# A change to a kernel

A Trainium2 kernel in raw Bass. Each change is traced through the code before it is run; then its result is given, and at the end why.

## The inputs

From the reference program:

~~~python
kernel_name = 'mk_xattn_ffn_d4_seqx_r4_22c72f'
~~~

The reference program's inputs, by name, type and shape:

~~~text
x: float32 [8, 256, 256]
ctx_768: float32 [8, 256, 192]
mask_BxS2_bf1: bool [8, 256]
L0_xattn_Wq: float32 [256, 256]
L0_xattn_Wk: float32 [192, 256]
L0_xattn_Wv: float32 [192, 256]
L0_xattn_Wo: float32 [256, 256]
L0_ffn_Wr: float32 [256, 8]
L0_ffn_W1: float32 [8, 256, 1024]
L0_ffn_W2: float32 [8, 1024, 256]
L1_xattn_Wv: float32 [128, 256]
L1_xattn_bv: float32 [128]
L1_xattn_Wt: float32 [128, 192]
L1_xattn_bt: float32 [128]
L1_ffn_wqkv: float32 [2, 256, 1536]
L1_ffn_q_scale: float32 [2, 64]
L1_ffn_k_scale: float32 [2, 64]
L1_ffn_wo: float32 [2, 512, 256]
L1_ffn_ln_g: float32 [2, 256]
L1_ffn_ln_b: float32 [2, 256]
L1_ffn_w1: float32 [2, 256, 1364]
L1_ffn_b1: float32 [2, 1364]
L1_ffn_w2: float32 [2, 682, 256]
L1_ffn_b2: float32 [2, 256]
L2_xattn_Wq: float32 [256, 256]
L2_xattn_bq: float32 [256]
L2_xattn_Wk: float32 [192, 256]
L2_xattn_bk: float32 [256]
L2_xattn_Wv: float32 [192, 256]
L2_xattn_bv: float32 [256]
L2_xattn_Wo: float32 [256, 256]
L2_xattn_bo: float32 [256]
L2_xattn_scale: float32 [1]
L2_ffn_Wg: float32 [256, 8]
L2_ffn_W1: float32 [8, 256, 1024]
L2_ffn_b1: float32 [8, 1024]
L2_ffn_W2: float32 [8, 1024, 256]
L2_ffn_b2: float32 [8, 256]
L2_ffn_Ws1: float32 [256, 1024]
L2_ffn_bs1: float32 [1024]
L2_ffn_Ws2: float32 [1024, 256]
L2_ffn_bs2: float32 [256]
L3_xattn_Wq: float32 [256, 256]
L3_xattn_Wk: float32 [192, 256]
L3_xattn_Wv: float32 [192, 256]
L3_xattn_Wo: float32 [256, 256]
L3_xattn_bo: float32 [256]
L3_ffn_router_weight: float32 [16, 256]
L3_ffn_router_bias: float32 [16]
L3_ffn_w_gate: float32 [16, 128, 256]
L3_ffn_w_up: float32 [16, 128, 256]
L3_ffn_w_down: float32 [16, 256, 128]
~~~

## The kernel

This version passes the check below. Parts that the changes do not touch are left out, as marked.

~~~python
from contextlib import ExitStack
import numpy as np
import concourse.bass as bass
from concourse import mybir
F32 = mybir.dt.float32
BF16 = mybir.dt.bfloat16
F32R = mybir.dt.float32r
U8, U32, I32 = mybir.dt.uint8, mybir.dt.uint32, mybir.dt.int32
ALU = mybir.AluOpType
ACT = mybir.ActivationFunctionType
AX_X = mybir.AxisListType.X
ds = bass.ds
P = 128
B, S, D = 8, 256, 256
T = B * S
NT = T // P
KD = D // P
DC = 192
KC = [P, DC - P]
GROUP = 512
NG = T // GROUP
TPG = GROUP // P
EPS = 1e-5
HUGE = 1e30
HEADS, HD, SLOT = 16, 16, 32
# ... lines 26 to 28 left out
SLOT_ROWS = -(-(2 * T // P + E - 1) // 8) * 8 * P
E3, I3, NGRP3, TOPG3, TOPK3, SCALED3 = 16, 128, 4, 2, 4, 2.5
HSIM = 128
DEPTH, LH, LD, WIN = 2, 8, 64, 128
INNER = LH * LD
HID = int(D * 4 * 2 / 3)
HC_FF = -(-HID // P)
HPAD = HC_FF * P
# ... lines 37 to 51 left out
        self.sem, self.base = sem, base
    def __call__(self, n):
        return self.sem, self.base + n
    def spent(self, n):
        self.base += n
class Steps:
    def __init__(self, count, i=0, per=0):
        self.count, self.at, self.n = count, i * per, 0
    def mark(self, ins):
        self.n += 1
        return ins.then_inc(self.count.sem, 1)
    def settle(self, eng):
        eng.wait_ge(*self.count(self.at + self.n))
    def link(self, eng, ins):
        self.mark(ins)
        self.settle(eng)
class Core:
    def __init__(self, nc, ctx, dram):
        self.nc, self.ctx, self.dram, self.counts, self.tensors = nc, ctx, dram, {}, 0
        for names, base in ((SIGNALS, START), (DMA_SIGNALS, 0)):
            for name in names:
                self.counts[name] = Signal(ctx.enter_context(nc.semaphore(name)), base)
        self.x = self.sb("x_res", [P, NT, D])
        self.xT = self.sb("xn_T", [P, KD, T])
        self.xn = self.sb("xn_tok", [P, NT, D])
        self.ctxT = self.sb("ctx_T", [P, 2, T])
        self.eye = self.sb("eye", [P, 3 * P])
        self.ident = self.eye[:, P:2 * P]
        self.stats = self.sb("x_stats", [P, NT, 2, 3])
        self.ones = self.sb("ones", [P, P])
        self.half = self.sb("pow_half", [P, 2, P])
        self.zero = self.sb("zero", [P, 1, D])
        self.ps = ctx.enter_context(nc.psum_tensor("ps", [P, 8, 512], F32))
    def sb(self, name, shape, dt=F32, ctx=None):
        self.tensors += 1
# ... lines 87 to 92 stand in the diff
        def raise_signals(eng, quarter):
            for name in SIGNALS[quarter::4]:
# ... lines 95 to 97 left out
        def _(dve):
            raise_signals(dve, 0)
        @block.tensor
        def _(pe):
            raise_signals(pe, 1)
        @block.scalar
        def _(act):
            raise_signals(act, 2)
        @block.gpsimd
        def _(pool):
            raise_signals(pool, 3)
            nc.gpsimd.memset(c.ones[:], 1.0).then_inc(set_up.sem, 1)
            nc.gpsimd.memset(c.half[:, 0], 0.5).then_inc(set_up.sem, 1)
            nc.gpsimd.memset(c.half[:, 1], -0.5).then_inc(set_up.sem, 1)
            nc.gpsimd.memset(c.zero[:], 0.0).then_inc(set_up.sem, 1)
            pool.sem_inc(set_up.sem, START)
            pool.wait_ge(*set_up(4))
# ... lines 115 to 119 left out
        def _(sp):
            sp.dma_start(c.dram["out"], c.x[:]).then_inc(stored.sem, 16)
            sp.wait_ge(*stored(16))
    stored.spent(16)
NORM_GROUPS = ((0, 4), (4, NT))
def tile_stats(c, t):
    tile = c.x[:, t] if isinstance(t, int) else c.x[:, ds(t, 1)].squeeze(1)
    stats = c.stats[:, t] if isinstance(t, int) else c.stats[:, ds(t, 1)].squeeze(1)
    return c.nc.vector.bn_stats(stats.rearrange("p a b -> p (a b)"), tile)
# ... lines 129 to 135 left out
        diff, scaled, both, square = self.diff[at], self.scaled[at], self.sum[at], self.square[at]
# ... lines 137 to 142 left out
def norm_phase(c, transposed=True, fetch=None):
    nc, ctx = c.nc, ExitStack()
    stepped, variance, powered = c.sig("dve_step"), c.sig("variance"), c.sig("powered")
    normed, turned, put = c.sig("normed"), c.sig("turned"), c.sig("xT_put")
    RING = 4
    count = [0]
    with ctx:
        def sb(name, shape):
            return c.sb("ln_" + name, shape, ctx=ctx)
        rstd, var = sb("rstd", [P, NT]), sb("var", [P, NT])
        moments = Moments(c, sb, [P, NT])
        block = ctx.enter_context(nc.Block(no_gpsimd_drain=True))
        @block.vector
        def _(dve):
            step = Steps(stepped)
            for lo, hi in NORM_GROUPS:
                st, at = c.stats[:, lo:hi], (slice(None), slice(lo, hi))
# ... lines 160 to 170 left out
        def _(pool):
            for n, (lo, hi) in enumerate(NORM_GROUPS):
                pool.wait_ge(*variance(n + 1))
                nc.gpsimd.tensor_tensor(rstd[:, lo:hi], var[:, lo:hi], c.half[:, 1, lo:hi], ALU.pow
                                        ).then_inc(powered.sem, 1)
            pool.wait_ge(*powered(len(NORM_GROUPS)))
        if fetch:
            @block.sync
            def _(sp):
                fetch(sp)
# ... lines 181 to 186 stand in the diff
                    pe.wait_ge(*normed(t + 1))
                    for k in range(KD):
# ... lines 189 to 194 stand in the diff
                    act.wait_ge(*turned(t + 1))
                    nc.scalar.copy(c.xT[:, :, t * P:(t + 1) * P],
                                   c.ps[:, t % RING, 0:D].rearrange("p (k t) -> p k t", k=KD)).then_inc(put.sem, 1)
    stepped.spent(count[0])
    for sgn, n in ((variance, len(NORM_GROUPS)), (powered, len(NORM_GROUPS)), (normed, NT)):
        sgn.spent(n)
# ... lines 201 to 203 left out
def shifted_norm_phase(c, z, zstats, w_in, affine, fetch):
    nc, ctx = c.nc, ExitStack()
# ... lines 206 to 209 left out
    normed, turned, put = c.sig("normed"), c.sig("turned"), c.sig("xT_put")
    RING, H = 4, D // 2
    S_BANK, R_BANK, F_BANK = 5, 6, 5
    count = [0]
    with ctx:
        def sb(name, shape):
            return c.sb("sn_" + name, shape, ctx=ctx)
        half, var = sb("half", [P, 2, NT, 2]), sb("var", [P, NT])
# ... lines 218 to 220 left out
        block = ctx.enter_context(nc.Block(no_gpsimd_drain=True))
        @block.vector
        def _(dve):
# ... lines 224 to 230 left out
            at = (slice(None), slice(None))
# ... lines 232 to 251 left out
        def _(pool):
            for n, (lo, hi) in enumerate(NORM_GROUPS):
                pool.wait_ge(*variance(n + 1))
                nc.gpsimd.tensor_tensor(mr[:, 1, lo:hi], var[:, lo:hi], c.half[:, 1, lo:hi], ALU.pow
                                        ).then_inc(powered.sem, 1)
            pool.wait_ge(*powered(len(NORM_GROUPS)))
        @block.sync
        def _(sp):
            fetch(sp)
        @block.tensor
# ... lines 262 to 267 stand in the diff
            nc.tensor.matmul(to, down, by_pair[:, :, :, :, 1], start=True, stop=False)
# ... lines 269 to 274 stand in the diff
                pe.wait_ge(*powered(n + 1))
                nc.tensor.matmul(out[:, :, lo:hi], raise_, rows[:, :, lo:hi], start=True, stop=False)
                nc.tensor.matmul(out[:, :, lo:hi, 0], wrap_up, rows[0:32, :, lo:hi, 1], start=False, stop=True
                                 ).then_inc(raised.sem, 1)
            for t in range(NT):
                if t >= RING:
                    pe.wait_ge(*put(t - RING + 1))
                pe.wait_ge(*normed(t + 1))
                for k in range(KD):
# ... lines 284 to 289 stand in the diff
        @block.scalar
        def _(act):
            act.wait_ge(*w_in(16))
            def put_half(dst, src, k):
                return nc.scalar.activation(dst, src, ACT.Identity, scale=affine[:, 0, k:k + 1], bias=affine[:, 1, k:k + 1])
            for t in range(NT):
# ... lines 296 to 298 left out
                put_half(c.xT[:, 1, t * P + 1:t * P + 1 + n], c.ps[:, t % RING, P:P + n], 1).then_inc(put.sem, 1)
# ... lines 300 to 302 left out
    for sgn, n in ((halves, 1), (shifted, 1), (variance, len(NORM_GROUPS)), (powered, len(NORM_GROUPS)),
                   (raised, len(NORM_GROUPS)), (raised_put, len(NORM_GROUPS)), (normed, NT), (turned, NT), (put, NT),
                   (first_set, 1), (first_made, 1)):
        sgn.spent(n)
def xattn_phase(c, tag, masked=False, scale=0.25, biased=False, scale_in=False):
    nc, ctx, dram = c.nc, ExitStack(), c.dram
# ... lines 309 to 312 left out
    (loaded, mstep, k_proj, k_put, k_rest, q_proj, q_put, q_rest, stepped, variance, powered, normed, turned, x_put, v_proj, v_put, scored, max_put, max_turned, topped, scored_T, exped, weighed, o_put, o_turned, inverted, o_normed, on_turned, on_put, y_done, y_added, bias_added) = (
        c.sig(n) for n in names)
# ... lines 315 to 319 left out
    PAIRS, HALF, CH, HPCH, SLOTS = HEADS // 2, HEADS // 2, 4, 4, 8
# ... lines 321 to 324 left out
    count = [0]
    ROWS_M = 3 * HD + masked
    MAX_AT = ROWS_M
    ROWS_S = ROWS_M + 1
    K_LOADS = 6 + 2 * masked
    with ctx:
        def sb(name, shape, dt=F32):
            return c.sb("xa_" + name, shape, dt, ctx)
# ... lines 333 to 356 left out
        block = ctx.enter_context(nc.Block(no_gpsimd_drain=True))
        S_BANK, M_BANK, O_BANK, Y_BANK, W_BANK = 0, 3, 5, 6, 7
# ... lines 359 to 394 left out
                sp.dma_start(c.ctxT[:, :, lo:hi], dram["ctxT"][:, :, lo:hi]).then_inc(ctx_in[0].sem, 16)
                lo, hi = GROUPS[0]
                sp.dma_start(c.x[:, lo:hi], dram["x"][:, lo:hi]).then_inc(x_in[0].sem, 16)
                sp.dma_start(c.eye[:], dram["ident"]).then_inc(ident_in.sem, 16)
# ... lines 399 to 450 left out
                sp.dma_start(c.ctxT[:, :, lo:hi], dram["ctxT"][:, :, lo:hi]).then_inc(ctx_in[1].sem, 16)
# ... lines 452 to 471 left out
        def _(pe):
# ... lines 473 to 553 left out
            def weigh(b, ch):
                pe.wait_ge(*exped(HEADS * b + HPCH * (ch + 1)))
                pe.wait_ge(*o_put(CH * b + ch))
                if ch == 0:
                    pe.wait_ge(*v_put(b + 1))
# ... lines 559 to 575 left out
            def turn_back(b):
                pe.wait_ge(*o_normed(2 * b + 2))
                pe.wait_ge(*topped(min(2 * b + 5, 2 * B)))
                for k in range(KD):
                    for qt in range(2):
                        ins = nc.tensor.transpose(c.ps[:, Y_BANK, k * S + qt * P:k * S + (qt + 1) * P],
                                                  on[:, qt, k * P:(k + 1) * P], c.ident[:])
                ins.then_inc(on_turned.sem, 1)
            def output(b):
                pe.wait_ge(*on_put(b + 1))
                for qt in range(2):
                    for k in range(KD):
# ... lines 588 to 603 stand in the diff
                if k == 2:
                    pe.wait_ge(*loaded(16 * n_loads))
                    project_values(0)
                elif k == 4:
                    turn_maxima(0, 0)
                elif k == 5:
# ... lines 610 to 615 stand in the diff
                    if k == 0:
                        turn_maxima(b, 1)
# ... lines 618 to 651 left out
        def _(act):
            bank = c.ps[:, W_BANK].rearrange("p (c t) -> p c t", c=KD)
# ... lines 654 to 891 left out
    for sgn in (variance, powered):
# ... lines 893 to 900 left out
        for sgn in (mask_in, ident_in, *ctx_in, *x_in):
# ... lines 902 to 904 left out
    for sgn in (k_sent, q_sent):
# ... lines 906 to 912 left out
    for sgn, n in ((k_proj, 1), (k_put, 1), (k_rest, 1), (q_proj, 1), (q_put, 1), (q_rest, 1),
                   (normed, 1), (turned, 1), (x_put, 1), (v_proj, 1), (v_put, 1), (scored, HEADS),
                   (max_put, HEADS), (max_turned, 2), (topped, 2), (scored_T, HEADS), (exped, HEADS), (weighed, CH),
                   (o_put, CH), (o_turned, 2), (inverted, 2), (o_normed, 2), (on_turned, 1), (on_put, 1), (y_done, 1),
                   (y_added, 1)):
# ... lines 918 to 937 left out
        ins = nc.tensor.transpose(c.ps[:, lg_bank, t * n:(t + 1) * n], lgT[0:n, t * P:(t + 1) * P],
                                  c.ident[0:n, 0:n])
    ins.then_inc(made.sem, 1)
def softmax_router(c, tag, top, weights, slots, rows_back, firsts, passed=None, shared=None):
    nc, ctx = c.nc, ExitStack()
    loaded, made, copied, step_s = c.sig("weights_in"), c.sig("logits"), c.sig("logitsT_put"), c.sig("dve_step")
    shifted, exped, chosen, counted = c.sig("shifted"), c.sig("exped"), c.sig("chosen"), c.sig("counted")
    with ctx:
        def sb(name, shape):
            return c.sb("ro_" + name, shape, F32, ctx)
# ... lines 948 to 952 left out
        before, run = sb("before", [P, 2, NT, E]), sb("run", [P, NT, E])
# ... lines 954 to 956 left out
        count = [0]
        def fetch(sp):
            sp.dma_start(wr[:], c.dram[tag + "wr"]).then_inc(loaded.sem, 16)
            sp.dma_start(upto[:], c.dram["upto"]).then_inc(loaded.sem, 16)
            sp.dma_start(own_row[:], c.dram["own_row"]).then_inc(loaded.sem, 16)
            for dst, name in ((tri, "tri8"), (edges, "tile_edges")):
                sp.dma_start(dst[:], c.dram[name].partition_broadcast(P)).then_inc(loaded.sem, 16)
            if shared:
                shared.fetch(sp)
        norm_phase(c, fetch=fetch)
        block = ctx.enter_context(nc.Block(no_gpsimd_drain=True))
# ... lines 968 to 981 left out
        def _(act):
            for g in range(NG):
                act.wait_ge(*made(g + 1))
                nc.scalar.copy(lgT[0:E, g * GROUP:(g + 1) * GROUP], c.ps[0:E, g % 2, :]).then_inc(copied.sem, 1)
            act.wait_ge(*shifted(1))
            nc.scalar.activation(pr[:].rearrange("p t e -> p (t e)"), v[:].rearrange("p t e -> p (t e)"),
                                 ACT.Exp).then_inc(exped.sem, 1)
            if shared:
                shared.activate(act, 0)
# ... lines 991 to 1066 left out
    for sgn in (shifted, exped, chosen, counted):
# ... lines 1068 to 1070 left out
def dispatch_phase(c, tag, top, slots, passed, xgT, load, shared=None):
    nc, ctx = c.nc, ExitStack()
    PART = 4
# ... lines 1074 to 1076 left out
    turned, put, passing = c.sig("turned"), c.sig("xT_put"), c.sig("dve_step")
    with ctx:
        xg = c.sb("di_rows", [P, 2, PART, D], ctx=ctx)
        block = ctx.enter_context(nc.Block(no_gpsimd_drain=True))
        @block.gpsimd
        def _(pool):
            pool.wait_ge(*zeroed(16 * B))
            for t in range(NT):
                for n in range(top):
                    nc.gpsimd.indirect_dma_start(c.dram["rows_in"], bass.IndirectOffsetOnAxis(slots[:, n, t:t + 1], 0),
                                                 c.xn[:, t], None).then_inc(sent.sem, 16)
            pool.wait_ge(*sent(16 * top * NT))
# ... lines 1089 to 1118 left out
        def _(act):
            if shared:
                with act.Fori(1, NG) as g:
                    shared.activate(act, g)
            with act.Fori(0, parts // 2) as i:
                for s in range(2):
                    act.wait_ge(*turned(2 * i + s + 1))
                    nc.scalar.copy(xgT[:, ds((2 * i + s) * PART, PART)].rearrange("p a k t -> p (a k t)"),
                                   c.ps[:, 6 * s:6 * s + 2].rearrange("p b n -> p (b n)")).then_inc(put.sem, 1)
        @block.vector
        def _(dve):
            if shared:
                with dve.Fori(1, NG) as g:
                    shared.add(dve, g)
            else:
                with dve.Fori(0, NT) as t:
                    xt = c.x[:, ds(t, 1)].squeeze(1)
                    nc.vector.scalar_tensor_tensor(xt, c.xn[:, ds(t, 1)].squeeze(1), passed[:, ds(t, 1)], xt, ALU.mult,
                                                   ALU.add).then_inc(passing.sem, 1)
# ... lines 1138 to 1154 left out
    def fetch(self, sp):
        for dst, name in ((self.w1, "w1s"), (self.w2, "w2s"), (self.b1, "b1s"), (self.b2[:], "b2s")):
            sp.dma_start(dst, self.c.dram["L2f_" + name]).then_inc(self.w_in.sem, 16)
# ... lines 1158 to 1192 left out
    def spent(self):
        self.w_in.spent(64)
        self.h_done.spent(FC * NG)
        self.h_put.spent(FC * NG)
        self.y_done.spent(TPG * NG)
        self.y_added.spent(TPG * NG)
def expert_phases(c, tag):
    nc, ctx, first = c.nc, ExitStack(), tag == "L0f_"
    top = 1 if first else 2
    tiles = tile_count(top)
    loads = 2 if first else 4
    QUART = NT // 4
    w_in, h_done, h_put = [c.sig("even_expert_in"), c.sig("odd_expert_in")], c.sig("h_done"), c.sig("h_put")
    y_done, y_put, summed = c.sig("y_done"), c.sig("y_put"), c.sig("y_added")
    out_stored, back = c.sig("tile_stored"), [c.sig(f"quarter{q}_back") for q in range(4)]
    with ctx:
# ... lines 1209 to 1229 left out
        block = ctx.enter_context(nc.Block(no_gpsimd_drain=True))
# ... lines 1231 to 1233 left out
        def experts(eng, body, after=None, pairs=(0, E // 2)):
# ... lines 1235 to 1243 left out
        def for_spare_tiles(eng, signals):
            used = eng.value_load(firsts[0:1, E:E + 1], min_val=0, max_val=tiles)
            with eng.Fori(used, tiles):
                for sgn, n in signals:
                    eng.wait_ge(*sgn(used * n))
                    eng.sem_inc(sgn.sem, n)
# ... lines 1250 to 1263 left out
        def _(pe):
            def ffn(n, par, pair):
# ... lines 1266 to 1276 left out
                    ins = nc.tensor.matmul(c.ps[:, 4, 0:D], h[:, f], w2[:, par, f], start=(f == 0),
                                           stop=(f == FC - 1))
# ... lines 1279 to 1284 stand in the diff
                for f in range(FC):
                    if not first and f == 0:
                        act.wait_ge(*w_in[par](pair * 16 * loads + 16 * loads))
                    act.wait_ge(*h_done(FC * n + f + 1))
                    nc.scalar.activation(h[:, f], c.ps[:, f % 4, 0:P], ACT.Relu if first else ACT.Silu,
                                         bias=0.0 if first else b1[:, par, f:f + 1]).then_inc(h_put.sem, 1)
            experts(act, activate)
            for_spare_tiles(act, [(h_put, FC)])
        @block.vector
        def _(dve):
# ... lines 1295 to 1305 left out
            for t in range(NT):
                if t % QUART == 0:
                    dve.wait_ge(*back[t // QUART](16 * top * QUART))
                xt = c.x[:, t]
                for n in range(top):
                    got = xgT[:, t].rearrange("p k t -> p (k t)") if n else c.xn[:, t]
                    if n:
                        dve.wait_ge(*summed(top * t + n))
                    nc.vector.scalar_tensor_tensor(xt, got, weights[:, n, t:t + 1], xt, ALU.mult, ALU.add
                                                   ).then_inc(summed.sem, 1)
# ... lines 1316 to 1318 left out
        def _(pool):
            pool.wait_ge(*out_stored(16 * tiles))
            for t in range(NT):
                for n in range(top):
                    got = xgT[:, t].rearrange("p k t -> p (k t)") if n else c.xn[:, t]
                    nc.gpsimd.indirect_dma_start(got, None, c.dram["rows_out"][0:tiles * P],
                                                 bass.IndirectOffsetOnAxis(rows_back[:, n, t:t + 1], 0)
                                                 ).then_inc(back[t // QUART].sem, 16)
            for q in range(4):
                pool.wait_ge(*back[q](16 * top * QUART))
# ... lines 1329 to 1338 left out
def route_groups(dve, nc, step, q, between):
# ... lines 1340 to 1372 left out
    HALF = NT // 2
    shape = [P, HALF, n, n]
    for half in range(2):
        at = slice(half * HALF, (half + 1) * HALF)
# ... lines 1377 to 1395 left out
        def sb(name, shape):
            return c.sb("gr_" + name, shape, F32, ctx)
        n, per = E3, E3 // NGRP3
        self.wr, self.cw = sb("wr", [P, KD, n]), sb("cw", [P, NT, n])
        self.tri4, self.tri16, self.bias = sb("tri4", [P, per, per]), sb("tri16", [P, n, n]), sb("bias", [P, 1, n])
# ... lines 1401 to 1404 left out
def grouped_layer(c):
    nc, ctx = c.nc, ExitStack()
    loaded, made, copied, step_s = c.sig("weights_in"), c.sig("logits"), c.sig("logitsT_put"), c.sig("dve_step")
# ... lines 1408 to 1412 left out
    UP = KD * I3
    WE = 2 * UP + D
    LG_BANK, PARKED, FIRST_JOIN = 7, 3, 4
    count = [0]
    with ctx:
# ... lines 1418 to 1424 left out
        def fetch(sp):
            sp.dma_start(q.wr[:], c.dram["L3f_wr"]).then_inc(loaded.sem, 16)
            sp.dma_start(w[:, 0], c.dram["L3f_w"][0]).then_inc(w_in[0].sem, 16)
            sp.dma_start(q.bias[:], c.dram["L3f_bias"].partition_broadcast(P)).then_inc(loaded.sem, 16)
            sp.dma_start(q.tri4[:], c.dram["tri4"].partition_broadcast(P)).then_inc(loaded.sem, 16)
            sp.dma_start(q.tri16[:], c.dram["tri16"].partition_broadcast(P)).then_inc(loaded.sem, 16)
            sp.dma_start(w[:, 1], c.dram["L3f_w"][1]).then_inc(w_in[1].sem, 16)
        norm_phase(c, fetch=fetch)
        block = ctx.enter_context(nc.Block(no_gpsimd_drain=True))
# ... lines 1434 to 1450 left out
        def _(sp):
            with sp.Fori(0, E3 // 2 - 1) as i:
                for par in range(2):
                    e = 2 * i + par
                    sp.wait_ge(*w_rest(e + 1))
                    sp.dma_start(w[:, par], c.dram["L3f_w"][ds(e + 2, 1)].squeeze(0)).then_inc(w_in[par].sem, 16)
# ... lines 1457 to 1562 left out
        def _(dve):
# ... lines 1564 to 1569 left out
            def expert(e, par, more, parks):
                if parked(e):
                    return
                for g in range(NG):
# ... lines 1574 to 1587 left out
                    if parks:
                        dve.wait_ge(*y_added((n + 1) * TPG))
                        t = n - (FIRST_JOIN if parks == (0, 1) else FIRST_JOIN + 4) * NG
                        xt = c.x[:, ds(t, 1)].squeeze(1)
                        for m, a in enumerate(parks):
                            if m:
                                dve.wait_ge(*joined(2 * t + m))
                            nc.vector.scalar_tensor_tensor(xt, park[a][:, ds(t, 1)].squeeze(1),
                                                           q.cw[:, ds(t, 1), a],
                                                           xt, ALU.mult, ALU.add).then_inc(joined.sem, 1)
# ... lines 1598 to 1612 left out
    for sgn in w_in:
        sgn.spent(16 * E3 // 2)
    for sgn in (w_lead, w_rest):
        sgn.spent(E3)
    for sgn in (h_done, gated, h_put, h_lead, h_rest):
        sgn.spent(NG * E3)
    y_done.spent(TPG * NG * E3)
# ... lines 1620 to 1704 stand in the diff
    names = ("weights_in", "dve_step", "z_staged", "h_turned", "h_put", "qkv_done", "squared", "v_put", "sq_summed",
             "rooted", "lengthed", "q_rotated", "k_rotated", "qk_turned", "qk_put", "pool_step", "dve_pair")
    (loaded, step_s, z_staged, h_turned, h_put, qkv_done, squared, v_put, summed, rooted, lengthed, q_rot, k_rot,
     qk_turned, qk_put, pool_s, pair_s) = (c.sig(n) for n in names)
    HC = INNER // P
    HALF = LD // 2
    with ctx:
        def sb(name, shape):
            return c.sb("lp_" + name, shape, F32, ctx)
# ... lines 1714 to 1716 left out
        sq, ss = sb("sq", [P, 2 * INNER]), sb("ss", [P, 2, 2 * LH])
        root, rn = sb("root", [P, 2, 2 * LH]), sb("rn", [P, 2, 2 * LH])
        block = ctx.enter_context(nc.Block(no_gpsimd_drain=True))
        SETUP = 6
        @block.sync
        def _(sp):
            sp.dma_start(gain[:], dram["L1f_gain"][d].partition_broadcast(P)).then_inc(loaded.sem, 16)
            sp.dma_start(rope[:], dram["rope"]).then_inc(loaded.sem, 16)
            fetch(sp)
# ... lines 1726 to 1756 left out
        def _(pe):
# ... lines 1758 to 1765 left out
            def project(i, tt):
                pe.wait_ge(*h_put(i + 1))
                pe.wait_ge(*lengthed(2 * i + max(tt - 1, 0)) if tt else lengthed(2 * i - 1))
                pe.wait_ge(*v_put(2 * i) if tt else v_put(2 * i - 1))
                for n in range(3):
                    for k in range(KD):
                        ins = nc.tensor.matmul(c.ps[:, 3 * tt + n, :], hs[:, k, tt * P:(tt + 1) * P],
                                               wqkv[:, k, n * INNER:(n + 1) * INNER],
                                               start=(k == 0), stop=(k == KD - 1))
                ins.then_inc(qkv_done.sem, 1)
            def turn_qk(i, tt, rows_put):
                pe.wait_ge(*q_rot(2 * i + tt + 1))
                pe.wait_ge(*k_rot(2 * i + tt + 1))
                for side in range(2):
                    n = 4 * i + 2 * tt + side
                    pe.wait_ge(*qk_put(n - 1))
# ... lines 1782 to 1792 left out
            with pe.Fori(1, B - 1) as i:
                project(i, 0)
                turn_qk(i - 1, 0, i + 1)
                project(i, 1)
                turn_rows(i + 1, qk_put(4 * i - 2))
                turn_qk(i - 1, 1, i + 2)
            project(B - 1, 0)
# ... lines 1800 to 1806 stand in the diff
            def put_rows(i):
                act.wait_ge(*h_turned(i + 1))
# ... lines 1809 to 1811 left out
            def take(i, tt, between=None):
                act.wait_ge(*qkv_done(2 * i + tt + 1))
                act.wait_ge(*summed(2 * i + tt))
                nc.scalar.activation(sq[:], c.ps[:, 3 * tt:3 * tt + 2, :].rearrange("p a b -> p (a b)"),
                                     ACT.Square).then_inc(squared.sem, 1)
                if between is not None:
                    put_rows(between)
                nc.scalar.copy(v[:, ds(2 * i + tt, 1)].squeeze(1), c.ps[:, 3 * tt + 2, :]).then_inc(v_put.sem, 1)
                act.wait_ge(*summed(2 * i + tt + 1))
                nc.scalar.activation(root[:, tt], ss[:, tt], ACT.Sqrt).then_inc(rooted.sem, 1)
            def put_qk(i, tt):
                for side, dst in ((0, qT), (1, kT)):
                    act.wait_ge(*qk_turned(4 * i + 2 * tt + side + 1))
                    nc.scalar.copy(dst[:, :, ds((2 * i + tt) * P, P)],
                                   c.ps[:, 7 - side, :].rearrange("p (h t) -> p h t", h=HC)).then_inc(qk_put.sem, 1)
# ... lines 1827 to 1876 left out
    for sgn, n in ((z_staged, 1), (h_turned, 1), (h_put, 1), (qkv_done, 2), (squared, 2), (v_put, 2), (summed, 2),
                   (rooted, 2), (lengthed, 2), (q_rot, 2), (k_rot, 2), (qk_turned, 4), (qk_put, 4)):
        sgn.spent(B * n)
def local_weighing(c, d, z, zstats, qT, kT, v, wo, mask, w, w_in):
    nc, ctx, dram = c.nc, ExitStack(), c.dram
# ... lines 1882 to 1884 left out
     weighed, o_put, y_done, added) = (c.sig(n) for n in names)
    HC = INNER // P
    AHEAD = 4
    with ctx:
        def sb(name, shape, dt=F32):
            return c.sb("lw_" + name, shape, dt, ctx)
# ... lines 1891 to 1893 left out
        mx, nm, rs = sb("mx", [P, LH, 2]), sb("nm", [P, LH, 2]), sb("rs", [P, LH, 2])
        rec, ot = sb("rec", [P, LH, 2]), sb("ot", [P, HC, S])
        vst = c.xT[:, 0, 0:2 * INNER].rearrange("p (t n) -> p t n", t=2)
        block = ctx.enter_context(nc.Block(no_gpsimd_drain=True))
# ... lines 1898 to 1904 left out
        def _(sp):
            sp.dma_start(w[:], dram["L1f_w1"][d]).then_inc(w_in.sem, 16)
        @block.gpsimd
        def _(pool):
            with pool.Fori(0, B) as i:
                for hc in range(HC):
                    pool.wait_ge(*scored(LH * (i - 1) + 2 * hc + 2))
                    nc.gpsimd.tensor_copy(qst[:, hc], qT[:, hc, ds(i * S, S)])
                    nc.gpsimd.tensor_copy(kst[:, hc], kT[:, hc, ds(i * S, S)]).then_inc(q_staged.sem, 1)
                pool.wait_ge(*weighed(LH // 2 * i))
                nc.gpsimd.tensor_copy(vst[:], v[:, ds(2 * i, 2)]).then_inc(v_staged.sem, 1)
            pool.wait_ge(*q_staged(HC * B))
# ... lines 1917 to 1922 stand in the diff
                pe.wait_ge(*q_staged(HC * i + hc + 1))
                pe.wait_ge(*exped(LH * i + h + 1 - AHEAD))
                bank = c.ps[:, 1 + h % AHEAD, :]
                nc.tensor.matmul(bank[:, 0:3 * WIN], identb[:], maskb[:], start=True, stop=False)
                nc.tensor.matmul(bank[:, 0:WIN], qst[r:r + LD, hc, 0:WIN], kst[r:r + LD, hc, 0:WIN],
# ... lines 1928 to 1937 left out
            def weigh(i, hc):
                pe.wait_ge(*p_put(LH * i + 2 * hc + 2))
                if hc == 0:
                    pe.wait_ge(*v_staged(i + 1))
                    pe.wait_ge(*o_put(2 * i))
                    pe.wait_ge(*added(2 * i))
# ... lines 1944 to 1980 left out
        def _(act):
            def weights(i, h):
                act.wait_ge(*negated(LH * i + h + 1))
                act.wait_ge(*p_turned(LH * i + h + 1 - AHEAD))
                for n, (lo, hi) in enumerate(SPLIT):
                    ins = nc.scalar.activation(pr[:, h % AHEAD, lo:hi], c.ps[:, 1 + h % AHEAD, lo:hi], ACT.Exp,
                                               bias=nm[:, h, n:n + 1], accum_out=rs[:, h, n:n + 1])
                ins.then_inc(exped.sem, 1)
            def put(i, h):
# ... lines 1990 to 2067 left out
    for sgn, n in ((q_staged, HC), (v_staged, 1), (scored, LH), (topped, LH), (negated, LH), (exped, LH),
                   (inverted, LH), (p_normed, LH), (p_turned, LH), (p_put, LH), (weighed, LH // 2), (o_put, 2),
                   (y_done, 1), (added, 2)):
        sgn.spent(B * n)
def local_attention(c, d, z, zstats, w, w_in):
    with ExitStack() as ctx:
# ... lines 2074 to 2076 left out
        def fetch(sp):
            sp.dma_start(wo[:], c.dram["L1f_wo"][d]).then_inc(c.sig("output_weights_in").sem, 16)
            sp.dma_start(mask[:], c.dram["window"]).then_inc(c.sig("output_weights_in").sem, 16)
# ... lines 2080 to 2083 left out
def local_ff(c, d, z, zstats, w1, w1_in, last):
    nc, ctx, dram = c.nc, ExitStack(), c.dram
    loaded, affine_in, joined = c.sig("weights_in"), c.sig("affine_in"), c.sig("x_joined")
    h_done, gated, h_put = c.sig("h_done"), c.sig("gated"), c.sig("h_put")
    y_done, added = c.sig("y_done"), c.sig("y_added")
    with ctx:
        def sb(name, shape):
            return c.sb("lf_" + name, shape, F32, ctx)
        w2 = sb("w2", [P, HC_FF, D])
        b1, b2, affine = sb("b1", [P, 2, HC_FF]), sb("b2", [1, D]), sb("affine", [P, 2, KD])
        def fetch(sp):
            sp.dma_start(affine[:], dram["L1f_affine"][d]).then_inc(affine_in.sem, 16)
            for dst, name in ((b1, "b1"), (w2, "w2"), (b2, "b2")):
                sp.dma_start(dst[:], dram["L1f_" + name][d]).then_inc(loaded.sem, 16)
# ... lines 2098 to 2106 left out
        block = ctx.enter_context(nc.Block(no_gpsimd_drain=True))
# ... lines 2108 to 2118 left out
        def _(pe):
            def rise(g, s, f):
# ... lines 2121 to 2124 left out
                for side in range(2):
                    for a, (wp, xp) in enumerate(((w1h, xh), (w1h, xl), (w1l, xh))):
                        for k in range(KD):
                            at = side * HPAD + f * P
# ... lines 2129 to 2132 left out
            def group(g, s, more):
# ... lines 2134 to 2139 left out
                pe.wait_ge(*added(TPG * g))
                for tt in range(TPG):
                    rows = slice(tt * P, (tt + 1) * P)
                    nc.tensor.matmul(c.ps[:, 4 + tt, 0:D], c.ones[0:1, :], b2[:], start=True, stop=False)
                    for f in range(NH):
                        for a, (hp, wp) in enumerate(((hh, w2h), (hl, w2h), (hh, w2l))):
# ... lines 2146 to 2151 stand in the diff
        def _(act):
            def lead_x(g):
                cols = slice(g * GROUP, (g + 1) * GROUP)
                nc.scalar.copy(xh[:, :, cols], c.xT[:, :, cols]).then_inc(x_lead.sem, 1)
            def group(g, s, more):
                for f in range(NH):
# ... lines 2158 to 2160 left out
                    nc.scalar.activation(gs[:, f % 2], c.ps[:, 2 * (f % 2) + 1, :], ACT.Gelu,
                                         bias=b1[:, 1, f:f + 1]).then_inc(gated.sem, 1)
# ... lines 2163 to 2175 left out
        def _(pool):
# ... lines 2177 to 2185 left out
            for g in range(NG):
                cols = slice(g * GROUP, (g + 1) * GROUP)
# ... lines 2188 to 2226 left out
            def _(sp):
                sp.wait_ge(*w_rest(NH))
                sp.dma_start(w1[:], dram["L1f_wqkv"][d + 1]).then_inc(c.sig("local_weights_in").sem, 16)
    w1_in.spent(16)
    loaded.spent(48)
    for sgn in (x_lead, x_rest):
        sgn.spent(NG)
    for sgn in (w_lead, w_rest):
        sgn.spent(NH + 1)
    for sgn in (h_done, gated, h_put, h_lead, h_rest):
# ... lines 2237 to 2241 left out
def local_transformer(c):
    with ExitStack() as ctx:
# ... lines 2244 to 2246 left out
        def fetch(sp):
            sp.dma_start(w[:], c.dram["L1f_wqkv"][0]).then_inc(w_in.sem, 16)
        norm_phase(c, transposed=False, fetch=fetch)
# ... lines 2250 to 2292 left out
    half = np.arange(0, LD, 2, dtype=f4)
# ... lines 2294 to 2299 left out
    for side, s in ((0, scale * f4(QK_SCALE)), (1, f4(1.0) / scale)):
# ... lines 2301 to 2304 left out
def _program(nc, dram, stages):
    with ExitStack() as ctx:
        c = Core(nc, ctx, dram)
        load_phase(c)
# ... lines 2309 to 2315 stand in the diff
            lambda: xattn_phase(c, "L3x_", biased=True),
# ... lines 2317 to 2321 left out
def _chunked(a, rows=P):
# ... lines 2323 to 2356 left out
    for name, rows in (("rows_in", SLOT_ROWS + T), ("rows_out", SLOT_ROWS)):
# ... lines 2358 to 2364 left out
~~~

## The check

Each version is built for the chip and then run in the instruction-level simulator with its race detector on. The run must end, and the outputs must be finite and agree with the reference within bounds. A version can fail by a data race, a semaphore race, a deadlock, NaN or inf, wrong values, a read of memory that it has not written, or a refusal by the build. The simulator fills memory that was never written with NaN and refuses most reads of bytes that still belong to an earlier tile.

## Change 1, to the kernel above

~~~diff
--- before.py
+++ after.py
@@ -87,6 +87,10 @@
         return (ctx or self.ctx).enter_context(self.nc.sbuf_tensor(f"{name}_{self.tensors}", shape, dt))
     def sig(self, name):
         return self.counts[name]
+    def keep_busy(self, n, bank, wide=3):
+        for _ in range(n):
+            self.nc.tensor.matmul(self.ps[:, bank, 0:wide * P], self.ones[:],
+                                  self.ones[:].unsqueeze(1).to_broadcast([P, wide, P]), start=True, stop=True)
 def load_phase(c):
     nc, set_up = c.nc, c.sig("set_up")
     with nc.Block() as block:
@@ -181,6 +185,7 @@
         if transposed:
             @block.tensor
             def _(pe):
+                c.keep_busy(1, 7)
                 for t in range(NT):
                     if t >= RING:
                         pe.wait_ge(*put(t - RING + 1))
@@ -189,6 +194,7 @@
                         ins = nc.tensor.transpose(c.ps[:, t % RING, k * P:(k + 1) * P], c.xn[:, t, k * P:(k + 1) * P],
                                                   c.ident[:])
                     ins.then_inc(turned.sem, 1)
+                    c.keep_busy(1, 7, 1)
             @block.scalar
             def _(act):
                 for t in range(NT):
@@ -262,6 +268,7 @@
         def _(pe):
             down, wrap_down = c.eye[:, P - 1:2 * P - 1], c.eye[96:P, 2 * P - 1:3 * P - 1]
             raise_, wrap_up = c.eye[:, P + 1:2 * P + 1], c.eye[0:32, 1:P + 1]
+            c.keep_busy(3, 4)
             pe.wait_ge(*halves(1))
             by_pair = half[:].rearrange("p a (b t) h -> p a b t h", t=2)
             to = c.ps[:, S_BANK, 0:2 * NT].rearrange("p (a b t) -> p a b t", a=2, t=2)
@@ -269,6 +276,7 @@
             nc.tensor.matmul(to[:, :, :, 1], wrap_down, by_pair[96:P, :, :, 0, 1], start=False, stop=True
                              ).then_inc(shifted.sem, 1)
             rows = mr[:].rearrange("p a (b t) -> p a b t", t=2)
+            c.keep_busy(2, 4)
             for n, (lo, hi) in enumerate(NORM_GROUPS):
                 out = c.ps[:, R_BANK + n, 0:2 * NT].rearrange("p (a b t) -> p a b t", a=2, t=2)
                 lo, hi = lo // 2, hi // 2
@@ -284,6 +292,7 @@
                     ins = nc.tensor.transpose(c.ps[:, t % RING, k * P:(k + 1) * P], zn[:, t, k * P:(k + 1) * P],
                                               c.ident[:])
                 ins.then_inc(turned.sem, 1)
+                c.keep_busy(1, 4, 1)
             pe.wait_ge(*first_set(1))
             nc.tensor.matmul(c.ps[:, F_BANK, 0:B], c.ones[0:1, :], first[:], start=True, stop=True
                              ).then_inc(first_made.sem, 1)
@@ -588,16 +597,24 @@
                         ins = nc.tensor.matmul(c.ps[:, Y_BANK, qt * D:(qt + 1) * D], onT[:, k, qt * P:(qt + 1) * P],
                                                wo[:, k], start=(k == 0), stop=(k == KD - 1))
                 ins.then_inc(y_done.sem, 1)
+            c.keep_busy(6, S_BANK)
             pe.wait_ge(*kw_in(16))
             if masked:
                 pe.wait_ge(*ctx_in[0](16))
+                c.keep_busy(4, S_BANK)
             project_keys(0)
+            c.keep_busy(2, S_BANK)
             turn_rows(0)
+            c.keep_busy(2, S_BANK)
             pe.wait_ge(*scaled(SCALES))
             project_queries(0)
+            c.keep_busy(2, S_BANK)
             project_keys(1)
+            c.keep_busy(2, S_BANK)
             turn_rows(1)
+            c.keep_busy(2, S_BANK)
             project_queries(1)
+            c.keep_busy(8, S_BANK)
             pe.wait_ge(*rows_set(16 * 2 * (1 + masked)))
             for k in range(STEPS):
                 step(-1, k)
@@ -610,6 +627,8 @@
                     project_keys(2)
                 elif k == 7:
                     turn_rows(2)
+                else:
+                    c.keep_busy(1, S_BANK)
             for b in range(B):
                 for k in range(STEPS):
                     step(b, k)
@@ -1279,6 +1298,8 @@
                 ins.then_inc(y_done.sem, 1)
             experts(pe, ffn)
             for_spare_tiles(pe, [(h_done, FC), (y_done, 1)])
+            pe.wait_ge(*back[2](16 * top * QUART))
+            c.keep_busy(8, 0)
         @block.scalar
         def _(act):
             def activate(n, par, pair):
@@ -1620,85 +1641,124 @@
     y_added.spent(TPG * NG * E3)
 def similarity_phase(c):
     nc, ctx = c.nc, ExitStack()
-    loaded, staged, projected, put = c.sig("weights_in"), c.sig("ctx_staged"), c.sig("qk_proj"), c.sig("qk_put")
-    squared, summed, rooted = c.sig("squared"), c.sig("sq_summed"), c.sig("rooted")
+    loaded, projected = c.sig("weights_in"), c.sig("qk_proj")
+    squared, summed, rooted, inverted, spread = (c.sig(n) for n in ("squared", "sq_summed", "rooted", "inverted",
+                                                                    "spread"))
     dotted, added, step_s = c.sig("y_done"), c.sig("y_added"), c.sig("dve_step")
+    H = B // 2
+    count = [0]
     with ctx:
         def sb(name, shape):
             return c.sb("si_" + name, shape, F32, ctx)
         w, b = sb("w", [P, 2, KD, HSIM]), sb("b", [P, 2])
-        vt, sq = sb("vt", [P, 2, 2, S]), sb("sq", [P, 2, 2 * S])
-        nrm = sb("nrm", [1, 2, 2 * S])
-        r = sb("r", [P, 2, 2 * S])
-        block = ctx.enter_context(nc.Block(no_gpsimd_drain=True))
-        H = B // 2
-        @block.sync
-        def _(sp):
+        vt, sq = sb("vt", [P, B, 2, S]), sb("sq", [P, 2, 2 * S])
+        nrm, inv = sb("nrm", [P, B, 2, 2]), sb("inv", [P, B, 2, 2])
+        diag, r = sb("diag", [P, 2, 2, P]), sb("r", [P, 2, 2, S])
+        def fetch(sp):
             sp.dma_start(w[:], c.dram["L1x_w"]).then_inc(loaded.sem, 16)
             sp.dma_start(b[:], c.dram["L1x_b"]).then_inc(loaded.sem, 16)
+        norm_phase(c, fetch=fetch)
+        block = ctx.enter_context(nc.Block(no_gpsimd_drain=True))
+        SUM_BANK, DOT_BANK, ROW_BANK = 2, 4, 6
         @block.tensor
         def _(pe):
+            def project(s):
+                bank = c.ps[:, s % 2, :]
+                pe.wait_ge(*squared(s - 1))
+                cols = slice(s * S, (s + 1) * S)
+                for k in range(KD):
+                    nc.tensor.matmul(bank[:, 0:S], w[:, 0, k], c.xT[:, k, cols], start=(k == 0), stop=(k == KD - 1))
+                for k, rows in enumerate(KC):
+                    ins = nc.tensor.matmul(bank[:, S:2 * S], w[0:rows, 1, k], c.ctxT[0:rows, k, cols],
+                                           start=(k == 0), stop=(k == 1))
+                ins.then_inc(projected.sem, 1)
+            def sum_squares(s):
+                pe.wait_ge(*squared(s + 1))
+                for n in range(4):
+                    ins = nc.tensor.matmul(c.ps[:, SUM_BANK + s // H, 4 * (s % H) + n:4 * (s % H) + n + 1],
+                                           sq[:, s % 2, n * P:(n + 1) * P], c.ones[:, 0:1], start=True, stop=True)
+                ins.then_inc(summed.sem, 1)
+            def compare(s):
+                pe.wait_ge(*added(s - 1))
+                for qt in range(2):
+                    nc.tensor.matmul(c.ps[:, DOT_BANK + s % 2, qt * S:(qt + 1) * S], vt[:, s, 0, qt * P:(qt + 1) * P],
+                                     vt[:, s, 1], start=True, stop=True)
+                pe.wait_ge(*spread(s + 1))
+                for kt in range(2):
+                    ins = nc.tensor.matmul(c.ps[:, ROW_BANK + s % 2, kt * P:(kt + 1) * P], c.ones[:], diag[:, s % 2, kt],
+                                           start=True, stop=True)
+                ins.then_inc(dotted.sem, 1)
             pe.wait_ge(*loaded(32))
-            with pe.Fori(0, H) as i:
-                for s in range(2):
-                    bank = c.ps[:, s, :]
-                    pe.wait_ge(*squared(2 * i))
-                    cols = ds((2 * i + s) * S, S)
-                    for k in range(KD):
-                        nc.tensor.matmul(bank[:, 0:S], w[:, 0, k], c.xT[:, k, cols], start=(k == 0),
-                                         stop=(k == KD - 1))
-                    for k, rows in enumerate(KC):
-                        ins = nc.tensor.matmul(bank[:, S:2 * S], w[0:rows, 1, k], c.ctxT[0:rows, k, cols],
-                                               start=(k == 0), stop=(k == 1))
-                    ins.then_inc(projected.sem, 1)
-                for s in range(2):
-                    pe.wait_ge(*squared(2 * i + s + 1))
-                    pe.wait_ge(*rooted(2 * i))
-                    nc.tensor.matmul(c.ps[0:1, 2 + s, :], c.ones[:, 0:1], sq[:, s], start=True, stop=True
-                                     ).then_inc(summed.sem, 1)
-                for s in range(2):
-                    pe.wait_ge(*added(2 * i))
-                    for qt in range(2):
-                        nc.tensor.matmul(c.ps[:, 6 + s, qt * S:(qt + 1) * S], vt[:, s, 0, qt * P:(qt + 1) * P],
-                                         vt[:, s, 1], start=True, stop=True)
-                    pe.wait_ge(*rooted(2 * i + s + 1))
-                    for qt in range(2):
-                        ins = nc.tensor.matmul(c.ps[:, 4 + s, qt * S:(qt + 1) * S], nrm[:, s, qt * P:(qt + 1) * P],
-                                               nrm[:, s, S:2 * S], start=True, stop=True)
-                    ins.then_inc(dotted.sem, 1)
+            project(0)
+            for s in range(1, H):
+                project(s)
+                sum_squares(s - 1)
+            project(H)
+            sum_squares(H - 1)
+            for s in range(H):
+                if s + 1 < H:
+                    project(H + s + 1)
+                sum_squares(H + s)
+                compare(s)
+            c.keep_busy(5, 0)
+            for s in range(H, B):
+                compare(s)
         @block.scalar
         def _(act):
             act.wait_ge(*loaded(32))
-            with act.Fori(0, H) as i:
-                for s in range(2):
-                    act.wait_ge(*projected(2 * i + s + 1))
-                    for side in range(2):
-                        part = c.ps[:, s, side * S:(side + 1) * S]
-                        nc.scalar.activation(vt[:, s, side], part, ACT.Identity, bias=b[:, side:side + 1])
-                        ins = nc.scalar.activation(sq[:, s, side * S:(side + 1) * S], part, ACT.Square,
-                                                   bias=b[:, side:side + 1])
-                    ins.then_inc(squared.sem, 1)
-                for s in range(2):
-                    act.wait_ge(*summed(2 * i + s + 1))
-                    nc.scalar.activation(nrm[:, s], c.ps[0:1, 2 + s, :], ACT.Sqrt).then_inc(rooted.sem, 1)
+            for s in range(B):
+                act.wait_ge(*projected(s + 1))
+                act.wait_ge(*summed(s - 1))
+                for side in range(2):
+                    part = c.ps[:, s % 2, side * S:(side + 1) * S]
+                    nc.scalar.activation(vt[:, s, side], part, ACT.Identity, bias=b[:, side:side + 1])
+                    ins = nc.scalar.activation(sq[:, s % 2, side * S:(side + 1) * S], part, ACT.Square,
+                                               bias=b[:, side:side + 1])
+                ins.then_inc(squared.sem, 1)
+                if s % H == H - 1:
+                    half = s // H
+                    act.wait_ge(*summed(s + 1))
+                    nc.scalar.activation(nrm[:, half * H:(half + 1) * H].rearrange("p s v t -> p (s v t)"),
+                                         c.ps[:, SUM_BANK + half, 0:4 * H], ACT.Sqrt).then_inc(rooted.sem, 1)
+        @block.gpsimd
+        def _(pool):
+            for s in range(B):
+                pool.wait_ge(*inverted(s // H + 1))
+                pool.wait_ge(*dotted(s - 1))
+                for kt in range(2):
+                    ins = nc.gpsimd.tensor_scalar(diag[:, s % 2, kt], c.ident, inv[:, s, 1, kt:kt + 1], None, ALU.mult)
+                ins.then_inc(spread.sem, 1)
+            pool.wait_ge(*spread(B))
         @block.vector
         def _(dve):
-            with dve.Fori(0, H) as i:
-                for s in range(2):
-                    step = Steps(step_s, 2 * i + s, 3)
-                    dve.wait_ge(*dotted(2 * i + s + 1))
-                    dve.wait_ge(*added(2 * i))
-                    step.link(dve, nc.vector.tensor_scalar(r[:, s], c.ps[:, 4 + s, :], 1e-8, None, ALU.max))
-                    step.link(dve, nc.vector.reciprocal(r[:, s], r[:, s]))
-                    step.link(dve, nc.vector.tensor_tensor(r[:, s], r[:, s], c.ps[:, 6 + s, :], ALU.mult))
-                    xt = c.x[:, ds(2 * (2 * i + s), 2)].rearrange("p t d -> p (t d)")
-                    nc.vector.tensor_tensor(xt, xt, r[:, s], ALU.add).then_inc(added.sem, 1)
-                    dve.wait_ge(*added(2 * i + s + 1))
-                    for t in range(2):
-                        tile_stats(c, 2 * (2 * i + s) + t)
+            step = Steps(step_s)
+            for s in range(B):
+                if s % H == 0:
+                    half = s // H
+                    at = slice(half * H, (half + 1) * H)
+                    dve.wait_ge(*rooted(half + 1))
+                    step.link(dve, nc.vector.tensor_scalar(nrm[:, at], nrm[:, at], 1e-18, None, ALU.max))
+                    nc.vector.reciprocal(inv[:, at], nrm[:, at]).then_inc(inverted.sem, 1)
+                    dve.wait_ge(*inverted(half + 1))
+                dve.wait_ge(*dotted(s + 1))
+                dve.wait_ge(*added(s - 1))
+                rs = r[:, s % 2].rearrange("p a n -> p (a n)")
+                for qt in range(2):
+                    step.mark(nc.vector.tensor_scalar(r[:, s % 2, qt], c.ps[:, ROW_BANK + s % 2, 0:S],
+                                                      inv[:, s, 0, qt:qt + 1], 1e8, ALU.mult, ALU.min))
+                step.settle(dve)
+                step.link(dve, nc.vector.tensor_tensor(rs, rs, c.ps[:, DOT_BANK + s % 2, :], ALU.mult))
+                xt = c.x[:, 2 * s:2 * s + 2].rearrange("p t d -> p (t d)")
+                nc.vector.tensor_tensor(xt, xt, rs, ALU.add).then_inc(added.sem, 1)
+                dve.wait_ge(*added(s + 1))
+                for t in range(2):
+                    tile_stats(c, 2 * s + t)
+            count[0] = step.n
     loaded.spent(32)
-    step_s.spent(3 * B)
-    for sgn in (projected, squared, summed, rooted, dotted, added):
+    step_s.spent(count[0])
+    for sgn in (rooted, inverted):
+        sgn.spent(2)
+    for sgn in (projected, squared, summed, spread, dotted, added):
         sgn.spent(B)
 def local_projections(c, d, z, qT, kT, v, t1, t2, wqkv, w_in, fetch):
     nc, ctx, dram = c.nc, ExitStack(), c.dram
@@ -1800,7 +1860,11 @@
             turn_qk(B - 2, 0, B)
             project(B - 1, 1)
             turn_qk(B - 2, 1, B)
+            pe.wait_ge(*lengthed(2 * B - 1))
+            pe.wait_ge(*v_put(2 * B - 1))
+            c.keep_busy(7, 0)
             turn_qk(B - 1, 0, B)
+            c.keep_busy(6, 0)
             turn_qk(B - 1, 1, B)
         @block.scalar
         def _(act):
@@ -1917,6 +1981,7 @@
             pool.wait_ge(*v_staged(B))
         @block.tensor
         def _(pe):
+            c.keep_busy(2, 0)
             pe.wait_ge(*pair_s(2))
             def score(i, h):
                 r, hc = LD * (h % 2), h // 2
@@ -2146,6 +2211,7 @@
                             ins = nc.tensor.matmul(c.ps[:, 4 + tt, 0:D], hp[:, slot(s, f), rows], wp[:, f], start=False,
                                                    stop=(f == NH - 1 and a == 2))
                     ins.then_inc(y_done.sem, 1)
+            c.keep_busy(8, 4)
             rise(0, 0, 0)
             groups(pe, group)
         @block.scalar
@@ -2309,7 +2375,7 @@
         layers = [
             lambda: xattn_phase(c, "L0x_", masked=True),
             lambda: expert_phases(c, "L0f_"),
-            lambda: (norm_phase(c), similarity_phase(c)),
+            lambda: similarity_phase(c),
             lambda: local_transformer(c),
             lambda: xattn_phase(c, "L2x_", biased=True, scale_in=True),
             lambda: expert_phases(c, "L2f_"),
~~~

### Trace

1. The diff in order.
 - `keep_busy(n, bank, wide)`: ones times broadcast ones into columns 0 to 128*wide of a bank, no increment.
 - `norm_phase`: bank 7. `shifted_norm_phase`: bank 4.
 - `xattn_phase`: bank 0 (`S_BANK`), before and between projections, and in steps of batch -1.
 - `expert_phases`: a PE wait on `back[2]`, then bank 0.
 - `similarity_phase`: rewritten with unrolled loops, banks 0-7, new signals `inverted` and `spread`, and its own norm call.
 - `local_projections`: two waits, then bank 0. `local_weighing`: bank 0. `local_ff`: bank 4.
 - `_program`: the separate `norm_phase(c)` is dropped.

2. `keep_busy` operands. `c.ones` is [P, 128] fp32, set by `nc.gpsimd.memset(c.ones[:], 1.0)` in `load_phase`, whose Pool waits `set_up(4)`. The output is 384 or 128 fp32 columns, below the 512 of one bank. The moving pattern [P, 3, 128] repeats with step 0, and a read may do that. The sums are 128, finite. Every call has `start=True`, which by the Trainium skill's PSUM page clears the written-bits of the bank it hits. An accumulation open in that bank would therefore lose its partial sum, so both open groups and foreign readers need checking at each site.

3. `norm_phase`: the transposes and ACT copies use `t % RING`, banks 0-3. Bank 7 has no reader there. `shifted_norm_phase`: ring 0-3, `S_BANK, R_BANK, F_BANK = 5, 6, 5`, with R reaching 6 and 7. Bank 4 is unused, so neither the pair of accumulating shift matmuls nor the raise pair is cleared.

4. Attention. Is bank 0 read by another engine when the fillers write it? The calls before the first projection come before any work on that bank in this block. For the calls between projections, ACT names `bank = c.ps[:, W_BANK]`, bank 7, and turns back go to `Y_BANK` 6. The bodies of `project_keys`, `turn_rows`, `project_queries` and `step` are left out. The printed names separate `S_BANK` 0-2 from `M_BANK` 3, and signals run scored, max_put, max_turned, topped, scored_T, exped. The fillers at k = 0, 1, 3, 6 lie in batch -1, where the first `turn_maxima(0, 0)` comes only at k = 4. No printed line reads bank 0 there. This stays a residual risk.

5. Experts. ACT reads banks 0-3 through `c.ps[:, f % 4, 0:P]`. Could the last such read overlap the eight fillers? PE waits `back[2](16 * top * QUART)`. Pool issues those gathers only after `out_stored(16 * tiles)`, hence after every used tile was stored, which follows its second product over `h` written by ACT. Spare tiles first wait for `used * n` and then add on `h_done`, `y_done`, `h_put` and `y_put`, so those counts cannot be met early. The wait asks for the full DMA amount and nothing later in PE feeds Pool, so it neither races nor blocks.

6. Similarity, PE and ACT. B = 8, H = 4.
 - `project(s)` writes bank s%2 after `squared(s - 1)`: project(2) needs 1, so ACT has read bank 0 of s = 0. project(7) needs 6, covering s = 5.
 - `sq[:, s % 2]` is rewritten after `summed(s - 1)`: s = 2 needs 1, so sum_squares(0) has read it.
 - `squared(-1)` uses the START margin raised at load, as `exped(... - AHEAD)` elsewhere does.
 - sum_squares writes one column per matmul: s = 5, n = 3 goes to bank 3, column 7. Each has `start=True`, but no column accumulates, and only bits are cleared.
 - ACT takes 16 columns of bank 2 after `summed(4)`. PE issues sum_squares(3) before any compare. From then sums go to bank 3, so ACT and PE are in different banks. The second root waits `summed(8)`.

7. Similarity, Pool and DVE.
 - After `rooted(1)`, DVE clamps `nrm[:, 0:4]`, settles, takes the reciprocal into `inv`, and increments `inverted`. Column order is side then tile, as `sq` has side*256 + tile*128, so `inv[:, s, 1, kt]` is the key side.
 - Pool builds `diag[:, s % 2, kt]` from SBUF `c.ident` and `inv`, both legal, and waits `dotted(s - 1)`: s = 2 needs 1, so compare(0) has read slot 0. `spread` sits on the second of two instructions, and each Q7 core does its share in order.
 - ones.T @ diag puts inv_k[j] in every row. DVE multiplies by inv_q and takes min with 1e8, matching the old max(|q||k|, 1e-8) under division. With the 1e-18 floor the product stays at most 1e36, finite.
 - `rs` is 512 wide, query tile then key, as in `DOT_BANK`. The add takes tiles 2s and 2s+1.
 - compare(s) rewrites banks 4 + s%2 and 6 + s%2 after `added(s - 1)`, so tile s-2 is done with both. Every DVE read after write passes through `settle` or `added`.

8. Can this cycle? compare(0) needs `spread(1)`, then `inverted(1)`, `rooted(1)`, `summed(4)`, all fed by earlier PE work. compare(4) needs `rooted(2)`, from sum_squares(7), issued before compare(3). No cycle appears. `keep_busy(5, 0)` there follows `squared(8)` waited in sum_squares(7), so ACT has left bank 0.

9. Counts: `dve_step` rises 2 + 8*3 = 26 = `step.n`; `rooted` and `inverted` by 2; `projected`, `squared`, `summed`, `spread`, `dotted`, `added` by 8; `loaded` by 32. All match `spent`. The fetch rides in the norm block, and PE and ACT still wait `loaded(32)`. `xT` is complete when the norm block ends. The new tensors come to about 28 KiB. Signal `spread` must be among `SIGNALS`, whose lines are left out.

10. `local_projections`: bank 0 last holds tile 2B-2, with tt = 0. `project(i, 0)` reuses it after `lengthed(2 * i - 1)` and `v_put(2 * i - 1)`. The new waits are the same pair for i = B. The following `turn_qk(B - 1, 0)` needs rotation of that tile anyway, so no new dependency loop arises. Turned outputs use banks 6 and 7.

11. `local_weighing`: two fillers in bank 0 precede all PE work of the block, and scores go to banks 1-4. `local_ff`: eight fillers in bank 4 come before `rise(0, 0, 0)`. The later y group there begins with its own `start=True` bias product, so the filler sum is overwritten.

12. Weighing: no traced line gives a fault. The riskiest access is the bank 0 filler between steps of batch -1, whose neighbours are partly unseen; the nearest fully printed risk, bank reuse in compare, is closed by `pe.wait_ge(*added(s - 1))`. The membership of `spread` in the signal list is the other residue. The version should pass.

Verdict before the run: it passes the check (chance of passing: 77 in 100).

### Result

The version passed the check. It also gave the right result on a Trainium2 chip.

## Why change 1 passed

A near version failed with a data race:

~~~text
PsumBankConflict: PSUM bank conflict (core 0): Activation READ(ps) and the earlier PE WRITE(ps) both use PSUM bank 3, partitions 0-31, and nothing orders them: the earlier instruction is PE instruction #1809 and engine Activation is only synchronized with PE instructions through #1800.
Prior Instruction I-4935 :  PE Matmult out=[dt.float32@ps_set+1536:[[4096, 128], [1, 384]]] in=[dt.float32@ones_7_set:[[128, 128], [0, 3], [1, 128]], dt.float32@ones_7_set:[[128, 128], [1, 128]]] start_tensor_calc=True stop_tensor_calc=True tile_size=(128, 128) tile_position=(0, 0) 
[cut]
~~~

From that version to this one:

~~~diff
--- before.py
+++ after.py
@@ -1701,5 +1701,5 @@
                 sum_squares(H + s)
                 compare(s)
-            c.keep_busy(5, 3)
+            c.keep_busy(5, 0)
             for s in range(H, B):
                 compare(s)
~~~

The likeliest place to break is the filler between the two compare loops, `c.keep_busy(5, 0)`. Its matmuls wait for nothing themselves, so the target bank must have no engine still reading it. The last reader of bank 0 is ScalarE at s = 6. PE has already executed `pe.wait_ge(*squared(s + 1))` inside sum_squares(7), which is `squared(8)`, so every projection read is finished.

The near version differs only in `c.keep_busy(5, 3)`. Bank 3 is `SUM_BANK + half` with half = 1, the bank of the second `ACT.Sqrt`. That read waits only for `summed(8)`, raised in sum_squares(7), and no PE wait before the fillers covers it.

The message agrees. The write starts at `ps_set+1536`, and 3 × 512 = 1536, with 384 columns. ScalarE is synchronized through PE #1800, likely the last sum matmul. Four matmuls of compare(3) and five fillers then reach #1809, likely the fifth filler. The columns overlap here, since ScalarE reads columns 0 to 15 and the fillers write columns 0 to 383. Disjoint columns would not help either: by the Trainium skill's PSUM page, a TensorE write and a ScalarE read of one bank and quadrant collide whatever the address. No chip run of the near version is shown.

The trace in hindsight. The forecast was right. Step 8 decided it: "follows `squared(8)` waited in sum_squares(7), so ACT has left bank 0". Step 6 supplied the other half, that the second root reads after `summed(8)`, though the trace did not say that bank 3 would have been unsafe for the filler. Recounted: `dve_step` 2 + 24 = 26, and the similarity tensors 28936 bytes, about 28 KiB. One sentence is false: step 7 says that every DVE read after write passes through `settle` or `added`, but the read of `inv` after the reciprocal is covered by `dve.wait_ge(*inverted(half + 1))`; the ordering holds all the same. Steps 4 and 9 rested partly on left-out lines. The pass settles for the simulator that `spread` resolves as a signal and that the bank use doubted in step 4 raises no conflict. Step 12 ranked the compare reuse above the filler that the near version got wrong.

To carry over. When an unsynchronised filler matmul is added, list every other engine's reads and writes of its PSUM bank in the same block, and for each find either the wait on PE, before the filler, that covers it, or a signal on a PE matmul after the filler that the other engine waits for; a signal raised before the filler that the reader itself waits for does not cover it.
